# A change to a kernel

A Trainium2 kernel in raw Bass. Each change is traced through the code before it is run; then its result is given, and at the end why.

## The inputs

From the reference program:

~~~python
kernel_name = 'mk_sandwich_d1_jaxref_r8_b0f2b5'
~~~

The reference program's inputs, by name, type and shape:

~~~text
L0_attn_x: float32 [8, 256, 256]
L0_attn_Wq: float32 [256, 256]
L0_attn_Wk: float32 [256, 64]
L0_attn_Wv: float32 [256, 64]
L0_attn_Wo: float32 [256, 256]
L0_attn_b_out: float32 [256]
L0_ffn_w_router: float32 [8, 256]
L0_ffn_wg: float32 [8, 640, 256]
L0_ffn_wu: float32 [8, 640, 256]
L0_ffn_wd: float32 [8, 256, 640]
L0_ffn_sg: float32 [2, 640, 256]
L0_ffn_su: float32 [2, 640, 256]
L0_ffn_sd: float32 [2, 256, 640]
~~~

## The kernel

This version passes the check below. Parts that the changes do not touch are left out, as marked.

~~~python
from contextlib import ExitStack
import concourse.bass as bass
from concourse import mybir
F32 = mybir.dt.float32
F32R = mybir.dt.float32r
BF16 = mybir.dt.bfloat16
U32 = mybir.dt.uint32
ALU = mybir.AluOpType
ACT = mybir.ActivationFunctionType
AXX = mybir.AxisListType.X
P = 128
NB = 8
NT = 16
NG = 8
NE = 8
IC = 5
TG = 4
SUB = (2 * NT * P + NE * (P - 1)) // P
WIDE = (SUB - NE + 1) // 2
SLIM = SUB - 2 * WIDE
UNITS = [u for _, u in sorted([((2 * k + 1) / (2 * WIDE), (2 * k, 2)) for k in range(WIDE)] +
                              [((2 * j + 1) / (2 * SLIM), (2 * WIDE + j, 1)) for j in range(SLIM)])]
NK = len(UNITS)
DENSE = TG * IC
CHUNKS = [(0, c % IC, 1) for c in range(DENSE)]
for k in range(NK):
    CHUNKS += [(k + 1, m, 1) for m in range(IC)] if UNITS[k][1] == 2 else [(k + 1, 0, 2), (k + 1, 2, 2), (k + 1, 4, 1)]
LAST = len(CHUNKS)
CHUNKS += [(NK + 1, c % IC, 1) for c in range(DENSE)]
NC = len(CHUNKS)
AHEAD = 20000
PIECES = ((0, 2), (2, 4), (4, 5))
EPS = 1e-5
LEAD = 7
START = -18
LAG = 16
EARLY = 55
JOIN = 64
LAST4 = NT - 4
SCALE = 8 ** -0.5
FRONT = {"f_stats": -94, "f_dev": -93, "f_qkv": -78, "f_taken": -79, "f_rope": -74, "f_first": -69, "f_second": -67, "f_third":
         -63, "q": -59, "k": -57}
FRONT0 = {"f_stats": -102, "f_dev": -93, "f_qkv": -79, "f_taken": -79, "f_rope": -80, "f_first": -73, "f_second": -72,
          "f_third": -67, "q": -67, "k": -67}
FRONT1 = {"f_stats": -98, "f_dev": -96, "f_qkv": -78, "f_taken": -79, "f_rope": -79, "f_first": -79, "f_second": -73, "f_third":
          -69, "q": -61, "k": -60}
BACK = {"b_turn": 47, "b_turned": 45, "b_out": 53, "b_taken": 53, "b_dev": 55, "b_add": 57, "b_stats2": 61, "b_dev2": 63,
        "b_norm2": 65, "b_turn2": 70, "b_high": 70, "b_low": 68, "b_route": 75, "b_kept": 75}
ORDER = "a 2 x b d l s0 s1 m0 s2 w v W V t m1 m2 m3 s3 T"
PICKS = ((0, 14), (14, 2))
TAILS = (3, 2, 1, 2, 2, 3, 1, 1, 3, 3, 1, 2, 1, 3)
RANK, TOKEN, ROWS0 = 11, 18, 19.0
PICK = {3: [(0, 0)], 4: [(0, 1)], 5: [(0, 2), (0, 3), (0, 4)], 6: [(0, 5), (0, 6)], 7: [(0, 7), (0, 8)], 8: [(0, 9), (1, 0), (1,
        1)], 9: [(1, 2), (1, 3), (1, 4), (1, 5), (1, 6), (1, 7), (1, 8), (1, 9)]}
CHOOSE = {9: [0], 10: [1, 2, 3, 4, 5, 6, 7], 11: [8], 12: [9, 10, 11, 12], 13: [13, 14], 14: [15], 15: [16, 17, 18], 16: [19],
          17: [20], 18: [21, 22]}
def sequence(c):
    return CHUNKS[c][0]
def first_of(q):
    return [c[0] for c in CHUNKS].index(q)
def narrow(c):
    return DENSE <= c < LAST and UNITS[sequence(c) - 1][1] == 1
def wide_of(c):
    return 128 * CHUNKS[c][2] if narrow(c) else 256 if DENSE <= c < LAST else 512
def ends(c):
    return CHUNKS[c][1] + CHUNKS[c][2] == IC
def user(q, m):
    return max(c for c in range(NC) if CHUNKS[c][0] == q and CHUNKS[c][1] <= m < CHUNKS[c][1] + CHUNKS[c][2])
def splits():
    at, first = [0], {}
# ... lines 71 to 90 left out
    def sides(n):
        for b in range(NB):
            for stages, lag in (((FRONT0, FRONT1)[b] if b < 2 else FRONT, LAG), (BACK, 16)):
                for what, at in stages.items():
                    for T in range(2):
                        if n == max(32 * b + at + lag * T, 4 * START):
                            out.append((what, 2 * b + T))
# ... lines 98 to 200 left out
def banks(stages):
    use, after, lates, pair, count, ring, crossed = {}, {}, {}, {}, [0] * 8, [3, 4, 5, 6], 0
    for s in stages:
        if s[0] == "ring":
            ring = list(s[1])
        elif s[0] in ("mean", "f_qkv", "early", "late", "turn", "back", "b_turn", "b_out", "b_turn2", "b_route"):
            n = 2 if s[0] == "late" else 1
            b = min((b for b in ring if b + n - 1 in ring), key=lambda b: max(ring.index(b + m) for m in range(n)))
            wide = max(pair.get(b + m, 0) for m in range(n))
            for m in range(n):
                ring.remove(b + m)
                ring.append(b + m)
            if n == 2:
                lates[s[1]] = (b, count[b], count[b + 1], wide)
                pair[b] = pair[b + 1] = s[1] + 1
            else:
                count[b] += 1
                use[s] = (b, count[b])
                after[s] = wide
        elif s[0] == "up" and not DENSE <= s[1] < LAST:
            b = 2 * (s[1] % 2)
            for m in range(2):
                count[b + m] += 1
                use["up", s[1], m] = (b + m, count[b + m])
        elif s[0] == "up":
            b = s[1] % 4
            count[b] += 1
            use[s] = (b, count[b])
        elif s[0] in ("rank", "token", "xt", "cross"):
            b = 6 + crossed % 2
            crossed += 1
            count[b] += 1
            use[s] = (b, count[b])
        elif s[0] == "down" and CHUNKS[s[1]][1] == 0:
            for b in (4 + sequence(s[1]) % 2,) if DENSE <= s[1] < LAST else (4, 5):
                count[b] += 1
                use["down", s[1], b] = (b, count[b])
    return use, after, lates
class Waits:
    def __init__(self, eng):
        self.eng, self.known = eng, {}
    def wait_ge(self, sem, value):
        if value > self.known.get(sem, 0):
            self.eng.wait_ge(sem, value)
            self.known[sem] = value
def build(nc, x, xt, wqkv, wo, bout, wr, wsh, wa, wb, wc, rope, cf32, cbf, crf, out):
    ctx = ExitStack()
    with ctx:
        def sem(name):
            return ctx.enter_context(nc.semaphore(name))
        def sb(name, shape, dt, stack=ctx):
            return stack.enter_context(nc.sbuf_tensor(name, shape, dt))
        PS = ctx.enter_context(nc.psum_tensor("PS", [P, 4096], F32))
        def bank(b, lo=0, hi=512):
            return PS[:, 512 * b + lo:512 * b + hi]
        X1 = sb("X1", [P, NT, 256], F32)
        first = ExitStack()
        XT = sb("XT", [P, 2, NT * P], F32, first)
        first.close()
        XH = sb("XH", [P, 2, NT * P], F32R)
        XL = sb("XL", [P, 2, NT * P], F32R)
        RAW0 = sb("RAW0", [P, 3840], F32)
        BN = sb("BN", [P, 51, 6], F32)
        MV = sb("MV", [P, 51, 2], F32)
        VE = sb("VE", [P, 48], F32)
        RS = sb("RS", [P, 48], F32)
        mhalf = sb("mhalf", [P, 1], F32)
        CF = sb("CF", [P, 512], F32)
        identf = CF[:, 0:128]
        LT = CF[:, 128:192]
# ... lines 271 to 276 left out
        CR = sb("CR", [P, 256], BF16)
        ES = sb("ES", [P, NT, NE], F32)
        CMB = sb("CMB", [P, NT, NE], F32)
        WRF = sb("WRF", [P, 16], F32)
        WRX = sb("WRX", [P, 2, 2, 8], F32R)
        behind = ExitStack()
        CTX = sb("CTX", [P, 2, 2, 256], F32, behind)
        CTT = sb("CTT", [P, 2, 256], F32, behind)
        YY = sb("YY", [P, 2, 256], F32, behind)
        BO = sb("BO", [P, 256], F32, behind)
        WO = sb("WO", [P, 2, 256], F32, behind)
        BB = sb("BB", [1, 3, 256], BF16, behind)
        BR = sb("BR", [1, 2, 256], F32, behind)
        B3 = sb("B3", [P, 256], BF16, behind)
        ones3 = sb("ones3", [P, 128], BF16, behind)
        EW = sb("EW", [P, NT, 2 * NE], F32, behind)
        behind.close()
        RAW1 = sb("RAW1", [P, 3840], F32)
        sb("rest", [P, 320], F32)
        att = ExitStack()
        def ab(name, shape, dt):
            return sb(name, shape, dt, att)
        QC = ab("QC", [P, 2, 32, 64], BF16)
        KC = ab("KC", [P, 2, NG, 2, 64], BF16)
        WQ = ab("WQ", [P, 2, 384], F32)
        ROPE = ab("ROPE", [P, 2, 16], F32)
        mean = ab("mean", [P, P], F32)
        RQ = ab("RQ", [P, 2, 384], F32)
        RA = ab("RA", [P, 2, 320], F32)
        RB = ab("RB", [P, 2, 320], F32)
        RR = ab("RR", [P, 2, 320], F32)
        RT = ab("RT", [P, 2, 320], F32)
        QT = ab("QT", [P, 3, 16, 256], BF16)
        KT = ab("KT", [P, 3, NG, 256], BF16)
        VZ = ab("VZ", [P, 4, 2, 4, 96], F32)
        YC = ab("YC", [P, 2, 256], F32)
        RC = ab("RC", [P, 2, 8], F32)
        NMT = ab("NMT", [48, 2, 256], BF16)
        NM = ab("NM", [P, 2, 2, 16], F32)
        NR = ab("NR", [P, 2, 16], F32)
        NBF = ab("NBF", [P, 2, 48], BF16)
        PF = ab("PF", [P, 3, 1536], F32)
        CB = ab("CB", [P, 2 * 128], BF16)
        ident = CB[:, 0:128]
        maskn = CB[:, 128:256]
        att.close()
        WH = [sb("WH0", [P, 3840], F32R)]
        WL = [sb("WL0", [P, 3840], F32R)]
        SS = sb("SS", [P, 2, 512], F32)
        HF = sb("HF", [P, 2, 512], F32)
        HH = sb("HH", [P, 4, 512], F32R)
        HL = sb("HL", [P, 4, 512], F32R)
        ACC = sb("ACC", [P, NT, 256], F32)
        early = ExitStack()
        RK = sb("RK", [P, 3, 1024], F32, early)
        E46 = sb("E46", [P, 2 * NT, SUB], BF16, early)
        OHV = sb("OHV", [P, 2 * NT, 2, SUB], BF16, early)
        ALO = sb("ALO", [P, 2 * NT, P], BF16, early)
        early.close()
        late = ExitStack()
        YG = sb("YG", [P, NT - 1, 2, 256], F32, late)
        late.close()
        RAW = [RAW0, RAW1]
        WH.append(sb("WH1", [P, 3840], F32R))
        WL.append(sb("WL1", [P, 3840], F32R))
        SG = sb("SG", [P, 3, 128], F32)
        SM = sb("SM", [P, 2, 16], F32)
        SELB = sb("SELB", [P, NT, NE], BF16)
        CNT = sb("CNT", [P, 8], F32)
        C64 = sb("C64", [P, 2, 8, 8], F32)
        NBK = sb("NBK", [P, 2, 8], F32)
        BASE = sb("BASE", [P, 2, 8], F32)
        CUM = sb("CUM", [P, 2, 8], F32)
        FST = sb("FST", [P, 2], F32)
        BACK1 = sb("BACK1", [P, 3, 8], F32)
        SL = sb("SL", [P, NT, NE], F32)
        EQ = sb("EQ", [P, NT, NE], F32)
        SAB = sb("SAB", [P, 2, NT], F32)
        SUMS = sb("SUMS", [P, NT], F32)
        WAB = sb("WAB", [P, 2, NT], F32)
        SIDX = sb("SIDX", [P, 2 * NT], U32)
        LOU = sb("LOU", [P, 2, 2 * NT], U32)
        LOF = sb("LOF", [P, 2, 2 * NT], F32)
        IDS = sb("IDS", [P, 2 * SUB], F32)
        XIDX = sb("XIDX", [P, SUB], U32)
        GE = sb("GE", [P, 2, NK, NE], F32)
        EB = sb("EB", [P, 2, NK], F32)
        WIDX = sb("WIDX", [P, NK], U32)
        XG = sb("XG", [P, 2, 2, 256], F32)
        XGH = sb("XGH", [P, 2, 512], F32R)
        XGL = sb("XGL", [P, 2, 512], F32R)
        YO = sb("YO", [P, 2, 2, 256], F32)
        XN2 = nc.dram_tensor("xn2", (NT * P, 256), F32, kind="Internal").ap()
        YS = nc.dram_tensor("ys", (SUB * P, 256), F32, kind="Internal").ap()
        full = [sem(f"full{b}") for b in range(8)]
        free = [sem(f"free{b}") for b in range(8)]
        d_x = [sem(f"d_x{b}") for b in range(NB)]
        d_q, d_k = ([sem(f"d_{n}{T}") for T in range(2)] for n in "qk")
        d_nm = [sem(f"d_nm{a}") for a in range(2)]
        d_cf, d_wq, d_rp, d_cb, d_wo, d_bo, d_wr, d_cr, d_out = (
            sem(n) for n in ("d_cf", "d_wq", "d_rp", "d_cb", "d_wo", "d_bo", "d_wr", "d_cr", "d_out"))
        d_raw = [[sem(f"d_raw{r}{k}") for k in range(3)] for r in range(2)]
        d_sh = [sem(f"d_sh{k}") for k in range(3)]
        d_xn, d_xg, d_ys = ([sem(f"{n}{k}") for k in range(2)] for n in ("d_xn", "d_xg", "d_ys"))
        d_yg = [sem(f"d_yg{i}") for i in range(NT)]
        picked = [sem(f"picked{k}") for k in range(2)]
        dn4, l_acc = sem("dn4"), sem("l_acc")
        zero = sem("zero")
        wo_s, wo_c, d_b3 = sem("wo_s"), sem("wo_c"), sem("d_b3")
        f_st, f_mv, f_ve, f_rs = (sem(n) for n in ("f_st", "f_mv", "f_ve", "f_rs"))
        d_xt = [sem(f"d_xt{b}") for b in range(NB)]
        centred = sem("centred")
        b_y, b_ve, b_rs, b_x1 = (sem(n) for n in ("b_y", "b_ve", "b_rs", "b_x1"))
        c_st, c_mv, c_ve, c_rs, c_x2, c_xh, c_nb = (sem(n) for n in ("c_st", "c_mv", "c_ve", "c_rs", "c_x2", "c_xh", "c_nb"))
        o_st, o_mv, o_ve, o_rs, o_n, o_y = (sem(n) for n in ("o_st", "o_mv", "o_ve", "o_rs", "o_n", "o_y"))
        r_a, r_r = sem("r_a"), sem("r_r")
        q_1, q_2, q_3, q_4 = (sem(f"q_{k}") for k in range(1, 5))
        k_1, k_2, k_3, k_4 = (sem(f"k_{k}") for k in range(1, 5))
        v_1 = sem("v_1")
        n_0, n_1, n_2, n_3 = (sem(f"n_{k}") for k in range(4))
        right0, top0, laid, n_m, scored, expd, pv, sums, zeroed, ev = (sem(n) for n in ("right0", "top0", "laid", "n_m", "scored", "expd", "pv", "sums", "zeroed", "ev"))
        wrs, w_hi, w_lo, h_hi, h_lo, dn, rt, x_hi, ymix = (
            sem(n) for n in ("wrs", "w_hi", "w_lo", "h_hi", "h_lo", "dn", "rt", "x_hi", "ymix"))
        silu, rs_, w_idx, lay = sem("silu"), sem("slots"), sem("w_idx"), sem("lay")
        stages = plan()
        use, after, lates = banks(stages)
        def wide(mask, k):
            return mask.unsqueeze(1).broadcast_to([P, k, 128])
        def parts_of(i):
            T = i % 2
            r = RQ[:, T, :]
            return (T, r, VZ[:, (i // 2) % 4, T, :, :].rearrange("p a (m x) -> p a m x", x=48), r[:, 320:384].rearrange("p (a m d) -> p a m d", m=2, d=8),
                    RR[:, i % 2, :].rearrange("p (h d) -> p h d", d=8),
                    RT[:, i % 2, :].rearrange("p (h d) -> p h d", d=8),
                    QC[:, T, :, :].rearrange("p h (s d) -> p h s d", d=8),
                    KC[:, T, :, :, :].rearrange("p h u (s d) -> p h u s d", d=8))
        def dense(c):
            return not DENSE <= c < LAST
        def both(c, src):
            n = wide_of(c)
            if narrow(c):
                o = src[:, 0:2 * n].rearrange("p (i m f) -> p i m f", m=2, f=128)
                return o[:, :, 0, :], o[:, :, 1, :]
            return src[:, 0:n], src[:, 512 - n:512]
        def raw_of(q):
            return (q + 1) % 2 if q else 0
        def gathered(k):
            return 16 * sum(UNITS[j][1] for j in range(k % 2, k + 1, 2))
        def mixed(e, c):
            if 0 <= c:
                b, k = use["up", c, 1] if dense(c) else use["up", c]
                e.wait_ge(free[b], k)
        def lowered(e, c):
            if c >= 0 and narrow(c):
                read(e, ("cross", c))
            elif c >= 0:
                e.wait_ge(h_lo, sum(not narrow(k) for k in range(c + 1)))
        def turned_in(e, i):
            e.wait_ge(d_q[i % 2], 16 * (i // 2 + 1))
            e.wait_ge(d_k[i % 2], 16 * (i // 2 + 1))
        def read(e, key):
            if key in use:
                b, k = use[key]
                e.wait_ge(free[b], k)
        def made(e, key):
            if key in use:
                b, k = use[key]
                e.wait_ge(full[b], k)
        block = ctx.enter_context(nc.Block())
        @block.tensor
        def _(eng):
            e = Waits(eng)
            def mm(o, l, r, start, stop=True):
                return eng.matmul(o, l, r, start=start, stop=stop, skip_group_check=True)
            def take(key):
                b, k = use[key]
                e.wait_ge(free[b], k - 1)
                e.wait_ge(n_m, after.get(key, 0))
                return b
            def half_turn(key, src, idn):
                c = take(key)
                for k in range(2):
                    t = eng.transpose(bank(c, 128 * k, 128 * k + 128), src[:, 128 * k:128 * k + 128], idn)
                t.then_inc(full[c], 1)
            def side(n, a, lo, hi):
                return KT[64 * a:64 * a + 64, n // 8 % 3, n % 8, lo:hi]
            def heads(n, a, lo, hi):
                g = n % 8
                return QT[64 * a:64 * a + 64, n // 8 % 3, 2 * g:2 * g + 2, lo:hi]
            def tops(k, c, a):
                for j in range(2):
                    at = 256 * j + 128 * a
                    t = mm(bank(c, at, at + 128), heads(k, a, 0, 128)[:, j, :], side(k, a, 0, 128), False)
                return t
            def turned(n):
                for T in range(2):
                    turned_in(e, 2 * (n // 8) + T)
            def early(k):
                turned(k)
                c = take(("early", k))
                mm(bank(c).rearrange("p (a t) -> p a t", a=4), ident, wide(maskn, 4), True, False)
                if k < LEAD:
                    tops(k, c, 0).then_inc(top0, 1)
                    e.wait_ge(top0, k + 1)
                    tops(k, c, 1).then_inc(full[c], 1)
            def pass2(n):
                for a in range(2):
                    e.wait_ge(d_nm[a], 16 * (n // 4 + 1))
                e.wait_ge(expd, n)
                o = [bank(a).rearrange("p (j t) -> p j t", j=2) for a in range(2)]
                v = bank(2).rearrange("p (a j t) -> p a j t", a=2, j=2)
                k = n + LEAD
                c = use["early", k][0] if k < 64 else None
                mm(v[:, 0, :, :], side(n, 0, 128, 256), heads(n, 0, 128, 256), True).then_inc(right0, 1)
                mm(o[1], side(n, 1, 0, 128), heads(n, 1, 0, 256), True)
                if k < 64:
                    tops(k, c, 0).then_inc(top0, 1)
                mm(o[0], side(n, 0, 0, 128), heads(n, 0, 0, 256), True).then_inc(scored, 1)
                e.wait_ge(right0, n + 1)
                mm(v[:, 1, :, :], side(n, 1, 128, 256), heads(n, 1, 128, 256), False).then_inc(scored, 1)
                if k < 64:
                    e.wait_ge(top0, k + 1)
                    tops(k, c, 1).then_inc(full[c], 1)
            def late(k):
                c, f0, f1, m = lates[k]
                cs = (c, c + 1)
                e.wait_ge(free[c], f0)
                e.wait_ge(free[c + 1], f1)
                e.wait_ge(n_m, m)
                for a in range(2):
                    mm(bank(cs[a]).rearrange("p (j t) -> p j t", j=2)[:, :, 128:256], ident, wide(maskn, 2), True, False)
                for j in range(2):
                    for a in range(2):
                        t = mm(bank(cs[a], 256 * j, 256 * j + 256), heads(k, a, 128, 256)[:, j, :], side(k, a, 0, 256), False)
                        if j:
                            t.then_inc(laid, 1)
            def weigh(n):
                b, g = n // 8, n % 8
                h, m = n // 2, n % 2
                e.wait_ge(zeroed, 2 * n + 2)
                e.wait_ge(v_1, 2 * b + 2)
                if m == 0:
                    e.wait_ge(ev, h)
                for kb in range(2):
                    for r in range(4):
                        j, a = r // 2, r % 2
                        at = 1024 + 256 * a + 128 * j if kb else 512 * a + 256 * j
                        n_q = 128 if kb else 256
                        o = PS[32 * r:32 * r + 32, 512 * 7 + 128 * kb:512 * 7 + 256]
                        t = mm(o, VZ[:, b % 4, kb, g // 2, 32 * m:32 * m + 32], PF[:, n % 3, at:at + n_q],
                               m + kb == 0, m == 1 and kb == 1)
                t.then_inc(pv, 1)
            def up(c):
                q, ic, n = CHUNKS[c]
                hi, lo = WH[q % 2], WL[q % 2]
# ... lines 532 to 534 left out
                if dense(c):
# ... lines 536 to 538 left out
                    for m in range(2):
                        o = bank(take(("up", c, m)))
                        k6 = 0
                        for k in range(2):
# ... lines 543 to 545 left out
                            for l, r in ((hi, xh), (hi, xl), (lo, xh)):
                                t = mm(o, l[:, at:at + 128], r, k6 == 0, k6 == 5)
                                k6 += 1
                        t.then_inc(full[use["up", c, m][0]], 1)
                    return
                read(e, ("xt", q - 1))
                b = take(("up", c))
                if narrow(c):
                    o = bank(b, 0, 256 * n)
                    k6 = 0
                    for k in range(2):
# ... lines 557 to 560 left out
                        for l, r in ((xh, wh), (xl, wh), (xh, wl)):
                            t = mm(o.rearrange("p (i c) -> p i c", c=256), l, r, k6 == 0, k6 == 5)
                            k6 += 1
                else:
                    for m in range(2):
                        o = bank(b, 256 * m, 256 * m + 256)
                        k6 = 0
                        for k in range(2):
# ... lines 569 to 571 left out
                            for l, r in ((hi, xh), (hi, xl), (lo, xh)):
                                t = mm(o, l[:, at:at + 128], r, k6 == 0 and m == 0, k6 == 5)
                                k6 += 1
                t.then_inc(full[b], 1)
            def cross(c):
                mixed(e, c)
                b = take(("cross", c))
                for i in range(CHUNKS[c][2]):
                    t = eng.transpose(bank(b, 128 * i, 128 * i + 128), HF[:, c % 2, 128 * i:128 * i + 128], identf)
                t.then_inc(full[b], 1)
            def down(c):
                q, ic, n = CHUNKS[c]
# ... lines 584 to 587 left out
                for k in range(parts):
# ... lines 589 to 595 left out
                    for m, (l, r) in enumerate(((HH, hi), (HH, lo), (HL, hi))):
                        t = mm(o, l[:, c % 4, 128 * k:128 * k + 128], r[:, at:at + 256], begins and m == 0, ends(c) and m == 2)
                    if c == NC - 1 and k % 2:
                        t.then_inc(dn4, 1)
                if c < NC - 1:
                    t.then_inc(dn, 1)
            def ranks():
                e.wait_ge(picked[0], 10)
                e.wait_ge(picked[1], 10)
                e.wait_ge(d_cr, 16)
                c = take(("rank", 0))
                mm(bank(c, 0, 128), CR[:, 0:128], SELB[:, :, :], True)
                for t in range(NT - 1):
                    mm(bank(c, 8 * t + 8, 128).rearrange("p (t e) -> p t e", e=8), CR[:, 128:256],
                       SELB[:, t, :].unsqueeze(1).broadcast_to([P, NT - 1 - t, NE]), False)
                for t in range(NT):
                    m = mm(bank(c, 128, 136), CR[:, 128:256], SELB[:, t, :], False)
                m.then_inc(full[c], 1)
            def tokens():
                e.wait_ge(rt, 20)
                c = take(("token", 0))
                for j in range(2 * NT):
                    m = mm(bank(c, 0, 2 * SUB), ALO[:, j, :], OHV[:, j, :, :].rearrange("p v s -> p (v s)"), j == 0, j == 2 * NT - 1)
                m.then_inc(full[c], 1)
            def turn_block(k):
                n = UNITS[k][1]
                e.wait_ge(d_xg[k % 2], gathered(k))
                c = take(("xt", k))
                for q in range(n):
                    for h in range(2):
                        at = 128 * n * h + 128 * q
                        t = eng.transpose(bank(c, at, at + 128), XG[:, k % 2, q, 128 * h:128 * h + 128], identf)
                t.then_inc(full[c], 1)
            for s in stages:
                what, i = s[0], s[1]
                if what == "mean":
                    e.wait_ge(zero, 1)
                    e.wait_ge(d_wq, 16)
                    c = take(s)
                    for k in range(2):
                        t = mm(bank(c, 0, 384), mean[:, :], WQ[:, k, :], k == 0, k == 1)
                    t.then_inc(full[c], 1)
                elif what == "f_qkv":
                    e.wait_ge(centred, 1)
# ... lines 640 to 642 left out
                    for k in range(2):
                        t = mm(bank(c, 0, 384), XT[:, k, 128 * i:128 * i + 128], WQ[:, k, :], k == 0, k == 1)
                    t.then_inc(full[c], 1)
                elif what == "early":
                    early(i)
                elif what == "late":
                    late(i)
                elif what == "turn":
# ... lines 651 to 653 left out
                    for T in range(2):
                        t = eng.transpose(o[0:48, 128 * T:128 * T + 128], NBF[:, T, :], ident)
                    t.then_inc(full[c], 1)
                elif what == "pass2":
                    pass2(i)
# ... lines 659 to 668 left out
                elif what == "b_out":
                    read(e, ("b_turn", i))
                    e.wait_ge(wo_c, 2)
                    e.wait_ge(d_b3, 48)
                    e.wait_ge(zero, 9)
                    c = take(s)
                    mm(bank(c, 0, 256), ones3[:, :], B3[:, :], True, False)
                    for k in range(2):
                        t = mm(bank(c, 0, 256), CTT[:, i % 2, 128 * k:128 * k + 128], WO[:, k, :], False, k == 1)
                    t.then_inc(full[c], 1)
                elif what == "b_turn2":
                    e.wait_ge(c_x2, i + 1)
                    half_turn(s, YY[:, i % 2, :], identf)
                elif what == "b_route":
# ... lines 683 to 685 left out
                    for k in range(2):
                        for a in (XH, XL):
                            t = mm(bank(c, 0, 16), a[:, k, 128 * i:128 * i + 128], WRX[:, k, :, :].rearrange("p a e -> p (a e)"),
                                   k == 0 and a is XH, k == 1 and a is XL)
                    t.then_inc(full[c], 1)
                elif what == "up":
                    up(i)
# ... lines 693 to 705 left out
        def _(eng):
# ... lines 707 to 709 left out
            def copy(o, i):
                return eng.activation(o, i, ACT.Copy)
            for s in stages:
# ... lines 713 to 771 left out
                elif what == "up":
                    n = wide_of(i)
                    b, k = use["up", i, 0] if dense(i) else use["up", i]
                    e.wait_ge(full[b], k)
                    mixed(e, i - 2)
                    ss = SS[:, i % 2, 0:n].rearrange("p (i f) -> p i f", f=128) if narrow(i) else SS[:, i % 2, 0:n]
# ... lines 778 to 807 left out
        def _(eng):
            e = Waits(eng)
            def normed(o, src, i):
                return eng.tensor_scalar(o, src, MV[:, i, 0:1], RS[:, i:i + 1], ALU.subtract, ALU.mult)
            def rope_part(i):
                T, r, vb, v, R, Rt, Q, K = parts_of(i)
                qk = r[:, 0:320].rearrange("p (h x d) -> p h x d", x=2, d=4)
                C = ROPE[:, T, 0:8].unsqueeze(1).broadcast_to([P, 40, 8])
                S = ROPE[:, T, 8:16].unsqueeze(1).broadcast_to([P, 40, 8]).rearrange("p h (x d) -> p h x d", d=4)
                rb = RB[:, T, :].rearrange("p (h x d) -> p h x d", x=2, d=4)
                read(e, ("f_qkv", i))
                e.wait_ge(d_rp, 16)
                eng.tensor_tensor(RA[:, T, :].rearrange("p (h d) -> p h d", d=8), r[:, 0:320].rearrange("p (h d) -> p h d", d=8), C, ALU.mult)
                eng.tensor_tensor(rb[:, :, 0, :], qk[:, :, 1, :], S[:, :, 0, :], ALU.mult)
                eng.tensor_tensor(rb[:, :, 1, :], qk[:, :, 0, :], S[:, :, 1, :], ALU.mult).then_inc(r_a, 1)
            def first(i):
                T, r, vb, v, R, Rt, Q, K = parts_of(i)
                e.wait_ge(r_a, i + 1)
                eng.tensor_tensor(RR[:, T, :], RA[:, T, :], RB[:, T, :], ALU.add).then_inc(r_r, 1)
                e.wait_ge(r_r, i + 1)
                e.wait_ge(zero, 5)
                e.wait_ge(d_q[T], 16 * (i // 2))
                eng.tensor_copy(Q[:, :, 0:3, :], R[:, 0:32, :].unsqueeze(2).broadcast_to([P, 32, 3, 8])).then_inc(q_1, 1)
            def second(i):
                T, r, vb, v, R, Rt, Q, K = parts_of(i)
                e.wait_ge(d_k[T], 16 * (i // 2))
                eng.tensor_copy(K[:, :, :, 1:6:2, :], R[:, 32:40, :].unsqueeze(2).unsqueeze(3).broadcast_to([P, 8, 2, 3, 8])).then_inc(k_1, 1)
                e.wait_ge(q_1, i + 1)
                eng.tensor_tensor(Rt[:, 0:32, :], R[:, 0:32, :], Q[:, :, 0, :], ALU.subtract).then_inc(q_2, 1)
                e.wait_ge(k_1, i + 1)
                eng.tensor_tensor(Rt[:, 32:40, :], R[:, 32:40, :], K[:, :, 0, 1, :], ALU.subtract).then_inc(k_2, 1)
            def third(i):
                T, r, vb, v, R, Rt, Q, K = parts_of(i)
                e.wait_ge(q_2, i + 1)
                eng.tensor_copy(Q[:, :, 3:5, :], Rt[:, 0:32, :].unsqueeze(2).broadcast_to([P, 32, 2, 8])).then_inc(q_3, 1)
                e.wait_ge(k_2, i + 1)
                eng.tensor_copy(K[:, :, :, 2:5:2, :], Rt[:, 32:40, :].unsqueeze(2).unsqueeze(3).broadcast_to([P, 8, 2, 2, 8])).then_inc(k_3, 1)
                e.wait_ge(q_3, i + 1)
                eng.tensor_tensor(Q[:, :, 5, :], Rt[:, 0:32, :], Q[:, :, 3, :], ALU.subtract).then_inc(q_4, 1)
                e.wait_ge(k_3, i + 1)
                eng.tensor_tensor(K[:, :, :, 0, :], Rt[:, 32:40, :].unsqueeze(2).broadcast_to([P, 8, 2, 8]), K[:, :, :, 2, :],
                                  ALU.subtract).then_inc(k_4, 1)
            def maxima(k, part):
# ... lines 851 to 853 left out
                if part == 0:
                    c = use["early", k][0]
                    made(e, ("early", k))
                    eng.tensor_reduce(o, bank(c).rearrange("p (h t) -> p h t", t=128), AXX, ALU.max, negate=True).then_inc(free[c], 1)
                else:
                    c = lates[k][0]
                    e.wait_ge(laid, 2 * k + 2)
                    eng.tensor_reduce(o.rearrange("p (j a) -> p a j", a=2), bank(c, 0, 1024).rearrange("p (a j t) -> p a j t", a=2, j=2),
                                      AXX, ALU.max, negate=True).then_inc(n_m, 1)
            def divide(k):
                b, a = k // 4, k % 4
                c = use["back", k][0]
                src = bank(c, 0, 256).rearrange("p (t h x) -> p t h x", t=2, x=16)
                made(e, ("back", k))
                read(e, ("back", k - 1))
                eng.reciprocal(RC[:, :, :], src[:, :, :, 8]).then_inc(sums, 1)
                made(e, ("b_turn", 2 * b - 3))
                e.wait_ge(sums, k + 1)
                eng.tensor_tensor(CTX[:, b % 2, :, 64 * a:64 * a + 64].rearrange("p t (h d) -> p t h d", d=8), src[:, :, :, 0:8],
                                  RC[:, :, :].unsqueeze(3).broadcast_to([P, 2, 8, 8]), ALU.mult).then_inc(free[c], 1)
            def prepare(k):
                if k < 3:
# ... lines 876 to 880 left out
                    e.wait_ge(wo_s, 2 * k + 2)
                    eng.tensor_scalar(src[:, :], src[:, :], MV[:, 48 + k, 0:1], None, ALU.subtract, ALU.bypass).then_inc(wo_c, 1)
                elif k == 3:
                    e.wait_ge(wo_c, 3)
# ... lines 885 to 932 left out
            def places():
# ... lines 934 to 937 left out
                eng.tensor_scalar(BACK1[:, 0, :], NBK[:, 0, :], 256.0, None, ALU.mult, ALU.bypass)
                eng.tensor_scalar(BACK1[:, 1, :], BASE[:, 1, :], 0.5, None, ALU.mult, ALU.bypass).then_inc(lay, 1)
                eng.tensor_tensor(SL[:, :, :], rank, BASE[:, 0, :].unsqueeze(1).broadcast_to([P, NT, NE]), ALU.add)
                e.wait_ge(lay, 3)
                eng.tensor_scalar(FST[:, 0:1], CUM[:, 0, 7:8], 2.0, float(SUB - NE), ALU.mult, ALU.max).then_inc(lay, 1)
                eng.tensor_tensor(EQ[:, :, :], rank, BACK1[:, 0, :].unsqueeze(1).broadcast_to([P, NT, NE]), ALU.is_ge).then_inc(free[c], 1)
                eng.scalar_tensor_tensor(out=BACK1[:, 2, :], in0=CUM[:, 0, :], scalar=-256.0, in1=BACK1[:, 1, :], op0=ALU.mult, op1=ALU.add).then_inc(lay, 1)
                e.wait_ge(lay, 4)
                eng.tensor_scalar(FST[:, 1:2], FST[:, 0:1], 128.0, None, ALU.mult, ALU.bypass).then_inc(lay, 1)
                e.wait_ge(lay, 6)
                eng.tensor_scalar(CUM[:, 1, :], CUM[:, 1, :], FST[:, 0:1], None, ALU.add, ALU.bypass)
                eng.tensor_scalar(BACK1[:, 1, :], BACK1[:, 2, :], FST[:, 1:2], None, ALU.add, ALU.bypass).then_inc(lay, 1)
                e.wait_ge(lay, 7)
                e.wait_ge(free[c], n)
                eng.tensor_tensor(EQ[:, :, :], EQ[:, :, :], BACK1[:, 1, :].unsqueeze(1).broadcast_to([P, NT, NE]), ALU.mult).then_inc(lay, 1)
                e.wait_ge(lay, 8)
                eng.tensor_tensor(SL[:, :, :], SL[:, :, :], EQ[:, :, :], ALU.add).then_inc(lay, 1)
                e.wait_ge(lay, 9)
                eng.tensor_tensor(SL[:, :, :], SL[:, :, :], SG[:, 2, :].rearrange(te, e=8), ALU.mult).then_inc(rt, 1)
            def choose(k):
# ... lines 958 to 999 left out
                elif k == 12:
                    eng.tensor_scalar(LOU[:, 0, :], SIDX[:, :], 127, None, ALU.bitwise_and, ALU.bypass)
                    eng.tensor_scalar(LOU[:, 1, :], SIDX[:, :], 7, None, ALU.logical_shift_right, ALU.bypass).then_inc(rs_, 1)
                    e.wait_ge(rs_, 1)
                    eng.tensor_copy(LOF[:, :, :], LOU[:, :, :]).then_inc(rs_, 1)
# ... lines 1005 to 1015 left out
                elif k == 13:
                    eng.tensor_tensor(GE[:, :, :, :], units.rearrange("p (w k) -> p w k", w=2).unsqueeze(3).broadcast_to([P, 2, NK, NE]),
                                      CUM[:, :, :].unsqueeze(2).broadcast_to([P, 2, NK, NE]), ALU.is_ge)
                    eng.tensor_tensor(EQ[:, :, :], EQ[:, :, :], CMB[:, :, :], ALU.mult).then_inc(rt, 1)
                    e.wait_ge(rt, 14)
# ... lines 1021 to 1027 left out
                    e.wait_ge(rs_, 6)
                    t = eng.tensor_scalar(WIDX[:, :], EB[:, 0, :], pcol, None, ALU.add, ALU.bypass)
                    t.then_inc(w_idx, 1)
                    return
# ... lines 1032 to 1044 left out
            def up(c):
# ... lines 1046 to 1049 left out
                else:
                    e.wait_ge(silu, c - DENSE + 1)
                e.wait_ge(full[b], k)
                e.wait_ge(h_hi, c - 1)
                lowered(e, c - 2)
# ... lines 1055 to 1072 left out
            def mix(i):
                tg, q = i // 4, i % 4
                b, k = use["down", IC * tg, 4 + q // 2]
                e.wait_ge(free[b], k)
                e.wait_ge(rt, 23)
                e.wait_ge(d_yg[i], 32)
                for k in range(2):
                    e.wait_ge(ymix, 2 * i + k)
                    eng.scalar_tensor_tensor(out=ACC[:, i, :], in0=YG[:, i % (NT - 1), k, :], scalar=WAB[:, k, i:i + 1], in1=ACC[:, i, :],
                                             op0=ALU.mult, op1=ALU.add).then_inc(ymix, 1)
            for s in stages:
# ... lines 1084 to 1127 left out
                elif what == "split":
                    q, m = s[1], s[2]
                    c = slice(768 * m, 768 * m + 768)
                    e.wait_ge(w_hi, IC * q + m + 1)
                    eng.tensor_tensor(WL[q % 2][:, c], RAW[raw_of(q)][:, c], WH[q % 2][:, c].bitcast(F32), ALU.subtract).then_inc(w_lo, 1)
# ... lines 1133 to 1166 left out
                    if t % 2 == 0:
                        e.wait_ge(dn4, t // 2 + 1)
                        for u in range(2):
                            e.wait_ge(ymix, 2 * (i + u) + 2)
                            eng.tensor_tensor(ACC[:, i + u, :], bank(b, 256 * u, 256 * u + 256), ACC[:, i + u, :], ALU.add).then_inc(l_acc, 1)
                    e.wait_ge(l_acc, t + 1)
                    eng.bn_stats(BN[:, i, :], ACC[:, i, :]).then_inc(o_st, 1)
                    e.wait_ge(o_st, i + 1)
                    eng.bn_aggr(MV[:, i, :], BN[:, i, :]).then_inc(o_mv, 1)
                elif what == "finish":
                    e.wait_ge(o_rs, i + 1)
                    normed(ACC[:, i, :], ACC[:, i, :], i).then_inc(o_n, 1)
                    if i == NT - 1:
                        e.wait_ge(o_n, i + 1)
                        e.wait_ge(o_y, i)
                        eng.tensor_tensor(X1[:, i, :], X1[:, i, :], ACC[:, i, :], ALU.add).then_inc(o_y, 1)
        @block.gpsimd
        def _(eng):
            e = Waits(eng)
            eng.memset(mean[:, :], 1.0 / 256).then_inc(zero, 1)
            eng.memset(mhalf[:, :], -0.5)
            eng.memset(QC[:, :, :, 48:64], 0.0).then_inc(zero, 1)
            eng.memset(KC[:, :, :, :, 48:64], 0.0).then_inc(zero, 1)
            e.wait_ge(zero, 3)
            eng.memset(KC[:, :, :, :, 48:51], 1.0).then_inc(zero, 1)
            eng.memset(VZ[:, :, :, :, :], 0.0).then_inc(zero, 1)
            e.wait_ge(zero, 5)
            eng.memset(VZ[:, :, :, :, :].rearrange("p b k a (m x) -> p (b k a m) x", x=48)[:, :, 8:9], 1.0).then_inc(zero, 1)
            e.wait_ge(zero, 6)
            eng.memset(ones3[:, :], 0.0).then_inc(zero, 1)
            eng.memset(B3[:, :], 0.0).then_inc(zero, 1)
            e.wait_ge(zero, 8)
            eng.memset(ones3[0:3, :], 1.0).then_inc(zero, 1)
            e.wait_ge(zero, 9)
            def deviation(i, ve, rs, k):
                eng.tensor_scalar(VE[:, i:i + 1], MV[:, i, 1:2], EPS, None, ALU.add, ALU.bypass).then_inc(ve, 1)
                e.wait_ge(ve, k + 1)
                eng.tensor_tensor(RS[:, i:i + 1], VE[:, i:i + 1], mhalf[:, :], ALU.pow).then_inc(rs, 1)
            def neg(m, part):
                src = NM[:, m % 2, :, :].rearrange("p t (i a) -> p t a i", a=2)
                nb = NBF[:, :, :].rearrange("p t (a s i) -> p t a s i", a=2, s=3)
                nr = NR[:, :, :].rearrange("p t (a i) -> p t a i", a=2)
                if part == 0:
                    for k in range(4):
                        read(e, ("early", 4 * m + k))
                    e.wait_ge(n_m, 4 * m + 4)
                    made(e, ("turn", m - 1))
                    eng.tensor_copy(nb[:, :, :, 0, :], src).then_inc(n_0, 1)
                elif part == 1:
# ... lines 1216 to 1223 left out
            def weights(q, k):
                lo, hi = PIECES[k]
                e.wait_ge(w_idx, 1)
                if q == 2:
                    made(e, ("token", 0))
                else:
                    e.wait_ge(w_lo, IC * (q - 2 if q > 2 else 0) + hi)
                eng.indirect_dma_start(RAW[raw_of(q)][:, 768 * lo:768 * hi], None, (wa, wb, wc)[k],
                                       bass.IndirectOffsetOnAxis(ap=WIDX[:, q - 1:q], axis=0)).then_inc(d_raw[q % 2][k], 16)
            def block_rows(k):
                e.wait_ge(rt, 21)
                for t in range(2):
                    e.wait_ge(d_xn[t], 16 * NT // 2)
                if k >= 2:
                    made(e, ("xt", k - 2))
                u, n = UNITS[k]
                for q in range(n):
                    eng.indirect_dma_start(XG[:, k % 2, q, :], None, XN2,
                                           bass.IndirectOffsetOnAxis(ap=XIDX[:, u + q:u + q + 1], axis=0)).then_inc(d_xg[k % 2], 16)
            def results(i):
                e.wait_ge(d_ys[0], 16 * ((NK + 1) // 2))
                e.wait_ge(d_ys[1], 16 * (NK // 2))
                e.wait_ge(dn, LAST)
                if i == NT - 1:
                    e.wait_ge(ymix, 2)
                for k in range(2):
                    eng.indirect_dma_start(YG[:, i % (NT - 1), k, :], None, YS,
                                           bass.IndirectOffsetOnAxis(ap=SIDX[:, NT * k + i:NT * k + i + 1], axis=0)).then_inc(d_yg[i], 16)
            def causal(n):
                e.wait_ge(expd, n + 1)
                for o in (PF[:, n % 3, 0:1024].rearrange("p (h t) -> p h t", t=256)[:, :, 0:128],
                          PF[:, n % 3, 1024:1536].rearrange("p (h t) -> p h t", t=128)):
                    eng.affine_select(out=o, in_=o, pattern=[[0, 4], [1, 128]], base=0, channel_multiplier=-1,
                                      compare_op=ALU.is_ge, fill=0.0).then_inc(zeroed, 1)
# ... lines 1258 to 1305 left out
        def _(eng):
            e = Waits(eng)
            def load_x(b):
                eng.dma_start(X1[:, 2 * b:2 * b + 2, :],
                              x[256 * b:256 * b + 256, :].rearrange("(t p) d -> p t d", p=P)).then_inc(d_x[b], 16)
            def load_xt(b):
                eng.dma_start(XT[:, :, 256 * b:256 * b + 256],
                              xt[:, 256 * b:256 * b + 256].rearrange("(k p) t -> p k t", p=P)).then_inc(d_xt[b], 16)
            load_xt(0)
            load_x(0)
            eng.dma_start(ROPE[:, :, :], rope).then_inc(d_rp, 16)
            eng.dma_start(CB[:, :].bitcast(mybir.dt.uint16), cbf).then_inc(d_cb, 16)
            load_xt(1)
            load_x(1)
            def constants():
                eng.dma_start(WO[:, :, :], wo.rearrange("(k p) n -> p k n", p=P)).then_inc(d_wo, 16)
                eng.dma_start(BO[:, :], bout).then_inc(d_bo, 16)
                eng.dma_start(WRF[:, :], wr).then_inc(d_wr, 16)
                eng.dma_start(CR[:, :].bitcast(mybir.dt.uint16), crf).then_inc(d_cr, 16)
            def shared(j, q):
                for k, (lo, hi) in enumerate(PIECES):
                    if q:
                        e.wait_ge(w_lo, IC * (NK - 1) + hi)
                    eng.dma_start(RAW[raw_of(q)][:, 768 * lo:768 * hi], wsh[j, :, 768 * lo:768 * hi]).then_inc(d_sh[k], 16)
            for s in stages:
                what, i = s[0], s[1]
                if what == "q":
# ... lines 1333 to 1335 left out
                    eng.dma_start_transpose(QT[:, b % 3, :, 128 * T:128 * T + 128],
                                            QC[:, T, :, :].rearrange("p h d -> p (h d)")).then_inc(d_q[T], 16)
                elif what == "k":
                    b, T = i // 2, i % 2
                    e.wait_ge(k_4, i + 1)
                    e.wait_ge(scored, 16 * (b - 2))
                    eng.dma_start_transpose(KT[:, b % 3, :, 128 * T:128 * T + 128],
                                            KC[:, T, :, :, :].rearrange("p n u d -> p (n u d)")).then_inc(d_k[T], 16)
                    if T and b < NB - 2:
                        load_xt(b + 2)
# ... lines 1346 to 1356 left out
                elif what == "prepare" and i == 4:
                    e.wait_ge(wo_c, 7)
                    e.wait_ge(zero, 8)
                    for r in range(3):
                        eng.dma_start(B3[r:r + 1, :], BB[:, r, :]).then_inc(d_b3, 16)
# ... lines 1362 to 1370 left out
                elif what == "split" and i == NK - 1 and s[2] == 4:
                    shared(1, NK + 1)
                elif what == "finish":
                    e.wait_ge(o_y, i + 1)
                    eng.dma_start(out[128 * i:128 * i + 128, :], X1[:, i, :]).then_inc(d_out, 16)
            eng.wait_ge(d_out, 16 * NT)
def _constants():
    import numpy as np
    inv = np.float32(1.0) / np.float32([1.0, 10.0, 100.0, 1000.0])
    ang = (np.arange(256, dtype=np.float32)[:, None] * inv[None, :]).astype(np.float32).astype(np.float64)
    c, s = np.cos(ang), np.sin(ang)
    rope = np.concatenate([c, c, -s, s], 1).astype(np.float32)
    rope = np.ascontiguousarray(rope.reshape(2, 128, 16).transpose(1, 0, 2))
    cf = np.zeros((128, 512), np.float32)
    cf[:, :128] = np.eye(128)
    cf[:, 128:192] = np.tril(np.ones((8, 8)), -1).reshape(1, 64)
    cf[:, 192:320] = np.arange(128)
    cf[:, 320] = np.arange(128)
    cf[:, 321:353] = np.tile(np.arange(16), 2)
    cf[:, 425:433] = 256 * np.arange(8) + 128
    cf[:, 433:441] = 256 * np.arange(8)
    cf[:, 441:441 + NK] = np.float32([u + n - 1 for u, n in UNITS]) / 2
    cf[:, 441 + NK:441 + 2 * NK] = np.float32([u + n - 1 for u, n in UNITS])
    cf[:, 361:425] = 256 * np.tril(np.ones((8, 8)), -1).reshape(1, 64)
    big = -1e30
    mn = np.triu(np.full((128, 128), big), 1)
    cb = np.concatenate([np.eye(128), mn], 1)
    cr = np.concatenate([np.triu(np.ones((128, 128)), 1), np.ones((128, 128))], 1)
    def bits(a):
        return (np.ascontiguousarray(a.astype(np.float32)).view(np.uint32) >> 16).astype(np.uint16)
    return rope, cf, bits(cb), bits(cr)
def kernel(L0_attn_x, L0_attn_Wq, L0_attn_Wk, L0_attn_Wv, L0_attn_Wo, L0_attn_b_out, L0_ffn_w_router,
           L0_ffn_wg, L0_ffn_wu, L0_ffn_wd, L0_ffn_sg, L0_ffn_su, L0_ffn_sd):
    import numpy as np
    import concourse.bacc as bacc
    from concourse.bass_utils import run_bass_kernel_spmd
    rope, cf, cb, cr = _constants()
    g = np.concatenate([np.asarray(L0_ffn_sg), np.asarray(L0_ffn_wg)], 0)
    u = np.concatenate([np.asarray(L0_ffn_su), np.asarray(L0_ffn_wu)], 0)
    d = np.concatenate([np.asarray(L0_ffn_sd), np.asarray(L0_ffn_wd)], 0)
    w1 = np.stack([g, u], 1).reshape(10, 2, 5, 128, 2, 128).transpose(0, 5, 2, 4, 1, 3)
    w2 = d.reshape(10, 256, 5, 128).transpose(0, 3, 2, 1)
    wffn = np.concatenate([w1.reshape(10, 128, 5, 512), w2], 3).reshape(10, 128, 3840)
    routed = wffn[2:].reshape(8 * 128, 3840)
    data = {
        "x": np.asarray(L0_attn_x).reshape(2048, 256),
        "xt": np.asarray(L0_attn_x).reshape(2048, 256).T,
        "wqkv": np.concatenate([np.asarray(L0_attn_Wq), np.asarray(L0_attn_Wk), np.asarray(L0_attn_Wv)], 1),
        "wo": np.asarray(L0_attn_Wo).reshape(4, 2, 4, 8, 256).transpose(0, 2, 1, 3, 4).reshape(256, 256),
        "bout": np.broadcast_to(np.asarray(L0_attn_b_out)[None, :], (128, 256)),
        "wr": np.asarray(L0_ffn_w_router).T.reshape(2, 128, 8).transpose(1, 0, 2).reshape(128, 16),
        "wsh": wffn[:2],
# ... lines 1423 to 1426 left out
        "cf32": cf,
        "cbf": cb,
        "crf": cr,
    }
    nc = bacc.Bacc("TRN2", target_bir_lowering=False, num_devices=1)
    arrays, args = {}, []
    for name, a in data.items():
        a = np.ascontiguousarray(a)
        arrays["in_" + name] = a
        args.append(nc.dram_tensor("in_" + name, a.shape, mybir.dt.from_np(a.dtype), kind="ExternalInput").ap())
    args.append(nc.dram_tensor("out_0", (2048, 256), F32, kind="ExternalOutput").ap())
# ... lines 1438 to 1441 left out
~~~

## The check

Each version is built for the chip and then run in the instruction-level simulator with its race detector on. The run must end, and the outputs must be finite and agree with the reference within bounds. A version can fail by a data race, a semaphore race, a deadlock, NaN or inf, wrong values, a read of memory that it has not written, or a refusal by the build. The simulator fills memory that was never written with NaN and refuses most reads of bytes that still belong to an earlier tile.

## Change 1, to the kernel above

~~~diff
--- before.py
+++ after.py
@@ -38,6 +38,7 @@
 JOIN = 64
 LAST4 = NT - 4
 SCALE = 8 ** -0.5
+NEVER = -1e30
 FRONT = {"f_stats": -94, "f_dev": -93, "f_qkv": -78, "f_taken": -79, "f_rope": -74, "f_first": -69, "f_second": -67, "f_third":
          -63, "q": -59, "k": -57}
 FRONT0 = {"f_stats": -102, "f_dev": -93, "f_qkv": -79, "f_taken": -79, "f_rope": -80, "f_first": -73, "f_second": -72,
@@ -316,9 +317,9 @@
         NR = ab("NR", [P, 2, 16], F32)
         NBF = ab("NBF", [P, 2, 48], BF16)
         PF = ab("PF", [P, 3, 1536], F32)
-        CB = ab("CB", [P, 2 * 128], BF16)
+        CB = ab("CB", [P, 166], BF16)
         ident = CB[:, 0:128]
-        maskn = CB[:, 128:256]
+        corner = CB[:, 128:160]
         att.close()
         WH = [sb("WH0", [P, 3840], F32R)]
         WL = [sb("WL0", [P, 3840], F32R)]
@@ -400,8 +401,6 @@
         silu, rs_, w_idx, lay = sem("silu"), sem("slots"), sem("w_idx"), sem("lay")
         stages = plan()
         use, after, lates = banks(stages)
-        def wide(mask, k):
-            return mask.unsqueeze(1).broadcast_to([P, k, 128])
         def parts_of(i):
             T = i % 2
             r = RQ[:, T, :]
@@ -471,10 +470,15 @@
             def turned(n):
                 for T in range(2):
                     turned_in(e, 2 * (n // 8) + T)
+            def corners(o):
+                n = o.shape[1]
+                for i in range(4):
+                    own = slice(32 * i, 32 * i + 32)
+                    mm(o[own, :, own], ident[own, own], corner[own, :].unsqueeze(1).broadcast_to([32, n, 32]), True, False)
             def early(k):
                 turned(k)
                 c = take(("early", k))
-                mm(bank(c).rearrange("p (a t) -> p a t", a=4), ident, wide(maskn, 4), True, False)
+                corners(bank(c).rearrange("p (a t) -> p a t", a=4))
                 if k < LEAD:
                     tops(k, c, 0).then_inc(top0, 1)
                     e.wait_ge(top0, k + 1)
@@ -504,7 +508,7 @@
                 e.wait_ge(free[c + 1], f1)
                 e.wait_ge(n_m, m)
                 for a in range(2):
-                    mm(bank(cs[a]).rearrange("p (j t) -> p j t", j=2)[:, :, 128:256], ident, wide(maskn, 2), True, False)
+                    corners(bank(cs[a]).rearrange("p (j t) -> p j t", j=2)[:, :, 128:256])
                 for j in range(2):
                     for a in range(2):
                         t = mm(bank(cs[a], 256 * j, 256 * j + 256), heads(k, a, 128, 256)[:, j, :], side(k, a, 0, 256), False)
@@ -1188,7 +1192,13 @@
             eng.memset(QC[:, :, :, 48:64], 0.0).then_inc(zero, 1)
             eng.memset(KC[:, :, :, :, 48:64], 0.0).then_inc(zero, 1)
             e.wait_ge(zero, 3)
-            eng.memset(KC[:, :, :, :, 48:51], 1.0).then_inc(zero, 1)
+            eng.memset(KC[:, :, :, :, 48:51], 1.0)
+            e.wait_ge(d_cb, 16)
+            for T in range(2):
+                own = slice(51 + 3 * T, 54 + 3 * T)
+                eng.tensor_copy(QC[:, T, :, own], CB[:, 160:163].unsqueeze(1).broadcast_to([P, 32, 3]))
+                t = eng.tensor_copy(KC[:, T, :, :, own], CB[:, 163:166].unsqueeze(1).unsqueeze(2).broadcast_to([P, NG, 2, 3]))
+            t.then_inc(zero, 1)
             eng.memset(VZ[:, :, :, :, :], 0.0).then_inc(zero, 1)
             e.wait_ge(zero, 5)
             eng.memset(VZ[:, :, :, :, :].rearrange("p b k a (m x) -> p (b k a m) x", x=48)[:, :, 8:9], 1.0).then_inc(zero, 1)
@@ -1392,9 +1402,9 @@
     cf[:, 441:441 + NK] = np.float32([u + n - 1 for u, n in UNITS]) / 2
     cf[:, 441 + NK:441 + 2 * NK] = np.float32([u + n - 1 for u, n in UNITS])
     cf[:, 361:425] = 256 * np.tril(np.ones((8, 8)), -1).reshape(1, 64)
-    big = -1e30
-    mn = np.triu(np.full((128, 128), big), 1)
-    cb = np.concatenate([np.eye(128), mn], 1)
+    own = np.arange(128)[:, None] // 32
+    j = np.arange(1, 4)[None, :]
+    cb = np.concatenate([np.eye(128), np.tile(np.triu(np.full((32, 32), NEVER), 1), (4, 1)), own < j, np.where(own == j, NEVER, 0)], 1)
     cr = np.concatenate([np.triu(np.ones((128, 128)), 1), np.ones((128, 128))], 1)
     def bits(a):
         return (np.ascontiguousarray(a.astype(np.float32)).view(np.uint32) >> 16).astype(np.uint16)
~~~

### Trace

1. The diff, hunk by hunk.
   - `NEVER = -1e30` becomes a module name, used only in `_constants`.
   - `CB` shrinks from 256 to 166 bf16 columns. `maskn` goes and `corner = CB[:, 128:160]` arrives.
   - `wide` goes.
   - `corners(o)` is added on TensorE: four 32x32 matmuls per call, each with start True.
   - `early` and `late` call `corners` in place of one K=128 mask matmul per bank.
   - On GpSimd, the memset of `KC[..., 48:51]` loses its increment. A wait on `d_cb` follows, then four copies into columns 51 to 56 of `QC` and `KC`, the last of them incrementing `zero`.
   - `_constants` builds a `cb` of 128 + 32 + 3 + 3 columns.

2. Is any removed name still read? `maskn` and `wide` stood in `early` and `late`, and both uses are replaced. The parameter list of `build` and the DMA `CB[:, :].bitcast(mybir.dt.uint16), cbf` are unchanged. The tile has 166 columns and `np.concatenate` gives 128 + 32 + 3 + 3 = 166. The boolean `own < j` is promoted to float, and `bits` converts it to bf16 bits. `CB` is the last tile of `att`, so no address before it moves, and it only shrinks.

3. Does the `zero` count still fit its waits? The increments are mean 1, QC 2, KC 3, last `KC` copy 4, VZ 5, VZ ones 6, ones3 7, B3 8, ones3 rows 9. The old count had the 48:51 memset as 4. `e.wait_ge(zero, 5)` in `first` and `e.wait_ge(zero, 9)` in `b_out` therefore keep their meaning.

4. Are the copies ordered after the bytes they overwrite? `QC[..., 48:64]` and `KC[..., 48:64]` are zeroed by increments 2 and 3, and `e.wait_ge(zero, 3)` precedes the copies. The unwaited memset touches 48:51 and the copies touch 51:54 (T = 0) and 54:57 (T = 1), so they are disjoint. Each Q7 core writes only its own 16 partitions, and each runs its instructions in sequence, so the last copy's completion over all eight cores covers the three before it. `CB` is read after `e.wait_ge(d_cb, 16)`, the full count.

5. Can that new wait hang? The sync engine issues `load_xt(0)`, `load_x(0)`, ROPE and `CB` with no wait in front of them. GpSimd waits on nothing of its own making. The wait only costs time.

6. Who protects these columns afterwards? `first`, `second` and `third` write groups `s` 0 to 5 of eight, which are columns 0 to 47. The K transposes are issued after `k_4`, whose printed wait is `e.wait_ge(k_4, i + 1)`; the `q` stage's waits are left out. The K chain reaches `zero` 5 through vector queue order: `first(i)` waits on it before `q_1`, and `second` waits on `q_1`. TensorE's read of `ident` is then also behind `d_cb`, through `turned_in`.

7. Is the mask algebra right? For T = 0, a query in block b holds `b < j` at columns 51 to 53, and a key in block c holds -1e30 where `c == j`. With b = 0, c = 2 the sum is -1e30; with b = 2, c = 1 it is 0; with b = c it is 0. T = 1 uses 54 to 56, so a T = 1 query against a T = 0 key adds 0. Within a block, `corner` is strictly upper, and `ident[own, own]` copies its row q onto output partition 32i + q. The whole strict upper triangle gets the mask.

8. Does `pass2` suffer, since it multiplies the same columns? Causal products keep their value. Non-causal ones inside a diagonal half become about -1e30, and the exponential gives 0. `causal` then fills 0 there anyway. `NBF` has s = 3 split rows per side, which fits columns 48 to 50. The DMA that places them is left out, but it was built for the three ones at `KC[48:51]`.

9. Do the written bits survive four starts in one bank? Per the Trainium skill on PSUM, `first_mm` clears the 2 KiB bank only on the quadrants the matmul writes. Corner i writes partitions 32i to 32i + 31, so its start leaves the other quadrants alone. After `corners` in `early`, quadrant 1 has bits on columns 128m + 32 to 128m + 63 for m = 0 to 3. `tops` with start False adds there and overwrites the clear columns. In `late`, the bits lie at 256j + 128 + 32i for 32 columns, and the 256-column products overwrite the rest. Every element is thus initialised.

10. Are the operands legal? Stationary [32, 32], moving [32, n, 32] with n = 4 or 2, output [32, n, 32] with step 128 in `early` and 256 in `late`; all start at partition 0, 32, 64 or 96, which are allowed tile positions. N is 128 or 64, inside one bank. All inputs are bf16 and the output is fp32.

11. Do the four corners collide with each other? They use different row tiles in one bank. AWS warns against different row tiles in one bank; the skill's measured error is for one bank × quadrant. Here the quadrants are disjoint.

12. Does a corner collide with the next `tops`? Corner 3 occupies rows 96 to 127 and writes quadrant 3 of bank c. `tops(k, c, 0)` occupies rows 0 to 63 and writes all four quadrants of that bank. For k < 7 nothing stands between them, and in `late` the same holds for bank cs[0] with corners 2 and 3. The old K=128 mask covered every row, so it could not run beside `tops`. The same code does separate a = 0 from a = 1 with `e.wait_ge(top0, k + 1)`, which shows that this hazard is live for the 64-row pair.

13. How far does that go? The skill's PSUM page reports the error for different row tiles "of one tiling mode". The corners are 32x32 tiles and `tops` are 64-row by 128-column tiles, so two modes meet here. Whether a change of mode lets the earlier tile finish, the skill does not say. Matmuls complete in program order, but that alone does not forbid overlap. This suspicion stays open.

14. Weights of the rest: the bank takes and `free` counts are unchanged, because `take` is still called once per stage and `late` keeps its three waits. No new semaphore increment is made on TensorE.

15. Weighing: the mask values, written bits, counts and shapes hold. The riskiest access is corner 2 or 3 against `tops(k, c, 0)` in one bank × quadrant, a possible PSUM race. Against it stands that the measured collision is limited to one tiling mode, and these are two. A pass is forecast by a small margin, with a data race as the alternative.

Verdict before the run: it passes the check (chance of passing: 56 in 100).

### Result

The version passed the check.

## Why change 1 passed

A near version failed with a data race:

~~~text
RaceCondition: Serialization hazard (Pool instruction with Q7 core 2 writing SBUF partitions 32-47 then Pool instruction with Q7 core 0 writing SBUF partitions 32-47): the earlier instruction is Pool instruction #9 and engine Pool is only synchronized with Pool instructions through #8 when the current instruction issues; two Q7 cores both reading, or both writing, the same 16 SBUF partitions at the same time can corrupt data and hang the Pool engine (seen on trn2 hardware). Make the Pool engine wait for the earlier instruction's completion before it issues the current one.
Earlier instruction:
[cut]
~~~

From that version to this one:

~~~diff
--- before.py
+++ after.py
@@ -318,5 +318,5 @@
         NBF = ab("NBF", [P, 2, 48], BF16)
         PF = ab("PF", [P, 3, 1536], F32)
-        CB = ab("CB", [P, 160], BF16)
+        CB = ab("CB", [P, 166], BF16)
         ident = CB[:, 0:128]
         corner = CB[:, 128:160]
@@ -1194,9 +1194,9 @@
             e.wait_ge(zero, 3)
             eng.memset(KC[:, :, :, :, 48:51], 1.0)
+            e.wait_ge(d_cb, 16)
             for T in range(2):
-                for j in range(1, 4):
-                    row = 50 + 3 * T + j
-                    eng.memset(QC[0:32 * j, T, :, row:row + 1], 1.0)
-                    t = eng.memset(KC[32 * j:32 * j + 32, T, :, :, row:row + 1], NEVER)
+                own = slice(51 + 3 * T, 54 + 3 * T)
+                eng.tensor_copy(QC[:, T, :, own], CB[:, 160:163].unsqueeze(1).broadcast_to([P, 32, 3]))
+                t = eng.tensor_copy(KC[:, T, :, :, own], CB[:, 163:166].unsqueeze(1).unsqueeze(2).broadcast_to([P, NG, 2, 3]))
             t.then_inc(zero, 1)
             eng.memset(VZ[:, :, :, :, :], 0.0).then_inc(zero, 1)
@@ -1403,5 +1403,7 @@
     cf[:, 441 + NK:441 + 2 * NK] = np.float32([u + n - 1 for u, n in UNITS])
     cf[:, 361:425] = 256 * np.tril(np.ones((8, 8)), -1).reshape(1, 64)
-    cb = np.concatenate([np.eye(128), np.tile(np.triu(np.full((32, 32), NEVER), 1), (4, 1))], 1)
+    own = np.arange(128)[:, None] // 32
+    j = np.arange(1, 4)[None, :]
+    cb = np.concatenate([np.eye(128), np.tile(np.triu(np.full((32, 32), NEVER), 1), (4, 1)), own < j, np.where(own == j, NEVER, 0)], 1)
     cr = np.concatenate([np.triu(np.ones((128, 128)), 1), np.ones((128, 128))], 1)
     def bits(a):
~~~

The change could most easily have broken on GpSimd, where columns 51 to 56 are filled behind the unwaited `eng.memset(KC[:, :, :, :, 48:51], 1.0)`.

The near version filled them with partial-partition memsets, such as `eng.memset(KC[32 * j:32 * j + 32, T, :, :, row:row + 1], NEVER)`. Pool's Q7 cores count from an operand's start partition. The 48:51 memset starts at 0, so core 2 writes partitions 32-47. The `KC` memset for j = 1 starts at 32, so core 0 writes those same partitions, with no wait between. The message reports exactly these cores and partitions. That the earlier instruction, #9, is the 48:51 memset is likely: `e.wait_ge(zero, 3)` would cover the memsets before it. The columns differ (48 to 50 against 51), so the rule concerns cores sharing 16 partitions, not bytes. It comes from the message.

The passing version uses `tensor_copy` on `QC[:, T, :, own]` and `KC[:, T, :, :, own]`. Both take all 128 partitions from 0, so core k always serves 16k to 16k+15 and runs its shares in sequence. The per-block values sit in `CB[:, 160:163]` and `CB[:, 163:166]`, read after `e.wait_ge(d_cb, 16)`.

The trace in hindsight. The forecast was right. Step 4 decided the Pool risk: all copies and the memset start at partition 0. Its "Each Q7 core writes only its own 16 partitions" holds here for that start; the step never said that another start shifts the map, the near version's fault.

Step 8 is false: "Non-causal ones inside a diagonal half become about -1e30" holds only for a key in a later 32-block. Query 0 with key 1 shares block 0, so its added columns sum to 0; `causal` fills it.

Step 5 is false: "GpSimd waits on nothing of its own making"; it waits on `zero`, which its own memsets increment.

Step 12 is loose on `late`: the four corners of bank cs[1] are issued between the corners of bank cs[0] and the first product there, though no wait is.

Step 6 rested partly on left-out `q` waits, step 8 on a left-out DMA. The simulator accepted the row tiles doubted in steps 12 and 13; the chip remains not run.

To carry over. When a change adds back-to-back Pool writes to partition slices, list each operand's start partition and check that no two unwaited instructions give the same 16 partitions to different Q7 cores, even if their columns are disjoint.
